# A change to a kernel

A Trainium2 kernel in raw Bass. Each change is traced through the code before it is run; then its result is given, and at the end why.

## The inputs

From the reference program:

~~~python
kernel_name = 'mk_conv_attn_hybrid_d2_conv_nhwc512_r4_5d5030'
~~~

The reference program's inputs, by name, type and shape:

~~~text
x: float32 [4, 16, 16, 128]
L0_conv_ln_g: float32 [128]
L0_conv_ln_b: float32 [128]
L0_conv_wq: float32 [128, 128]
L0_conv_bq: float32 [128]
L0_conv_wv: float32 [128, 128]
L0_conv_bv: float32 [128]
L0_conv_dw_w: float32 [128, 1, 7, 7]
L0_conv_dw_b: float32 [128]
L0_conv_pw_w: float32 [2, 128, 1, 1]
L0_conv_mq_w: float32 [128, 128]
L0_conv_mq_b: float32 [128]
L0_conv_mk_w: float32 [128, 128]
L0_conv_mk_b: float32 [128]
L0_conv_mv_w: float32 [128, 128]
L0_conv_mv_b: float32 [128]
L0_conv_mo_w: float32 [128, 128]
L0_conv_mo_b: float32 [128]
L0_conv_mlp_w: float32 [128, 128]
L0_conv_mlp_b: float32 [128]
L1_attn_w_qkv: float32 [384, 128]
L1_attn_w_proj: float32 [128, 128]
L1_attn_b_proj: float32 [128]
L1_ffn_Wq: float32 [512, 128]
L1_ffn_bq: float32 [512]
L1_ffn_ln_g: float32 [64]
L1_ffn_ln_b: float32 [64]
L1_ffn_keys0: float32 [64, 32]
L1_ffn_keys1: float32 [64, 32]
L1_ffn_expert_down: float32 [4096, 128]
L1_ffn_expert_up: float32 [4096, 128]
~~~

## The kernel

This version passes the check below. Parts that the changes do not touch are left out, as marked.

~~~python
from contextlib import ExitStack
import concourse.bass as bass
from concourse import mybir
ALU = mybir.AluOpType
ACT = mybir.ActivationFunctionType
X = mybir.AxisListType.X
F32 = mybir.dt.float32
F16 = mybir.dt.float16
BF16 = mybir.dt.bfloat16
U16 = mybir.dt.uint16
P = 128
B = 4
SIDE = 16
C = 128
NT = 2
N = NT * P
H = 8
DH = C // H
KS = 7
PADDED = SIDE + 6
G8 = 8
NP_ = G8 * G8
SEG = 16
# ... lines 24 to 26 left out
E = 128
LN_EPS = 1e-5
MARK = -3.0e38
LARGE = 3.0e38
# ... lines 31 to 36 stand in the diff
SLOT_SUMS = [
    (1, 1, 1, 53, -1, 8),
    (9, 9, 1, 43, -3, 4),
    (13, 13, 1, 29, -5, 2),
# ... lines 41 to 46 left out
SLOTS = 27
HC = 4
KC = HC * SLOTS
NCH = H // HC
# ... lines 51 to 57 stand in the diff
    "F6a": ["O0", "aT"],
    "F6b": ["msa"],
    "F7": ["zT", "mlp"],
    "F8": ["tT", "k1", "q1", "v1"],
    "F9a": ["route"],
# ... lines 63 to 66 left out
    "F11b": ["proj", "fT"],
}
EXPERT_JOBS = {
    "NS": ["keys"],
    "N0a": ["Q0", "Q1"],
    "N0b": ["qsT0", "S2_00", "S2_01", "qsT1", "S2_10", "S2_11", "norm"],
    "N1_0": [], "N1_1": [], "N1_2": [], "N1_3": [],
    "N2a": [], "N2b": [], "N2c": [],
# ... lines 75 to 81 stand in the diff
EXPERT_BANKS = [4, 5, 6, 7]
SLOT = ["N0a", "F5", "N0b", "A0", "F6a", "A1", "N1_0", "F6b", "N1_1", "A2", "F7", "N1_2", "F8", "N1_3", "A3", "F9a",
        "N2a", "A4", "F9b", "N2b", "F9c", "N2c", "F10", "N3a", "F11a", "N3b", "F11b", "N4", "N5", "N6"]
def schedule():
    out = [(s, 0) for s in ("A0", "A1", "A2", "A3", "NS", "A4")]
    for b in range(B + 1):
        for s in SLOT:
            image = {"N": b - 1, "F": b, "A": b + 1}[s[0]]
# ... lines 90 to 103 left out
WEIGHTS_A = [("ident", 128), ("wq", 128), ("lng", 128), ("lnb", 128), ("vecs", 8), ("pw", 2), ("refs", 2),
             ("iota", 16), ("hm", 8), ("dw", 49), ("wv2", 256), ("mq", 128), ("mk", 128), ("mv", 128),
# ... lines 106 to 109 left out
VEC = {n: i for i, n in enumerate(["lng", "lnb", "bq", "bv", "dwb", "mqb", "mkb"])}
# ... lines 111 to 116 left out
def build(nc, x_in, wa_in, wb_in, rows_in, out):
# ... lines 118 to 123 left out
    with ctx:
        def sb(name, shape, dt=F32):
            return ctx.enter_context(nc.sbuf_tensor(name, [P] + list(shape), dt))
        def sem(name):
            return ctx.enter_context(nc.semaphore(name))
# ... lines 129 to 135 stand in the diff
        ones = sb("ones", [P])
        def A(n):
            at, k = offA[n]
            return wa[:, at:at + k]
# ... lines 140 to 142 left out
        def vec(n):
            at = offA["vecs"][0] + VEC[n]
            return wa[:, at:at + 1]
        ident = A("ident")
        hm = A("hm")
        x_sb = sb("x_sb", [B, NT, C])
        stats = sb("stats", [4, NT, 6])
        mv = sb("mv", [4, NT, 2])
        veps = sb("veps", [4, NT])
        rstd = sb("rstd", [4, NT])
# ... lines 153 to 158 stand in the diff
        tanh_ = sb("tanh_", [2])
        crd = sb("crd", [3, 2])
        hatw = sb("hatw", [3, 2, SIDE])
        Wp = sb("Wp", [SIDE, SIDE])
        WTs = sb("WTs", [NT, NP_])
        ips = sb("ips", [C])
        vT = sb("vT", [2, NP_])
        khT = sb("khT", [NP_])
        vBD0 = sb("vBD0", [2, 4, 2, DH + 1])
        kBD0 = sb("kBD0", [2, H, NP_])
# ... lines 169 to 193 left out
        bias = sb("bias", [NT * H, 2, SEG])
# ... lines 195 to 199 left out
        onehot = sb("onehot", [HI * NCH * N], F16)
        OH = onehot[:, :].rearrange("p (n q v g) -> p n q v g", n=NCH * NT, q=4, v=HI)
# ... lines 202 to 209 left out
        S = early_part(4, 2 * Q).rearrange("p (t g e) -> p t g e", t=NT, g=2 * H)
# ... lines 211 to 213 left out
        nrm = sb("nrm", [NT * 2 * H])
# ... lines 215 to 223 left out
        cands = sb("cands", [2 * NT * H * CELLS])
        cand, candx = (cands[:, i * NT * H * CELLS:(i + 1) * NT * H * CELLS].rearrange(
            "p (g c) -> p g c", g=NT * H) for i in range(2))
        candm = cand
        lom = cands[:, 0:LO * NCH * N // 2].bitcast(F16).rearrange("p (l n) -> p l n", l=LO)
        c8 = sb("c8", [NT * H, 2, 8])
# ... lines 230 to 237 stand in the diff
        wn = sb("wn", [NT * H, SLOTS])
        W2 = sb("W2", [2, NCH * N], F16)
        eT = sb("eT", [3, NCH * N], U16)
        YTs = W2[:, :, :].rearrange("p s n -> p (s n)")[:, 0:2 * N].bitcast(F32)
# ... lines 242 to 258 left out
        x_loaded = [sem(f"x_loaded{b}") for b in range(B)]
        wa_loaded = sem("wa_loaded")
        wb_loaded = sem("wb_loaded")
# ... lines 262 to 268 stand in the diff
        xln_ready = sem("xln_ready")
        hatw_ready = sem("hatw_ready")
        kbd0_ready = sem("kbd0_ready")
# ... lines 272 to 307 left out
        def full(eng, job, b):
            k, n = jobs[job, b]
            eng.wait_ge(bank_full[k], n)
            return psum[k]
        def freed(ins, job, b):
            ins.then_inc(bank_free[jobs[job, b][0]], 1)
        def read_out(eng, job, b):
            k, n = jobs[job, b]
            eng.wait_ge(bank_free[k], n)
        def chained(eng, semaphore):
            count = [0]
            def link(ins):
                count[0] += 1
                ins.then_inc(semaphore, 1)
                eng.wait_ge(semaphore, count[0])
            return link
        def sampling_free(eng, b):
            if b >= 1:
                read_out(eng, "kh", b - 1)
                read_out(eng, "vh", b - 1)
            if b >= 2:
                read_out(eng, "O0", b - 2)
        def front_free(eng, b):
            if b >= 1:
                read_out(eng, "fT", b - 1)
# ... lines 333 to 338 stand in the diff
        @block.sync
        def _(sp):
            sp.dma_start(x_sb[:, 0, :, :], x_in[0]).then_inc(x_loaded[0], 16)
            sp.dma_start(wa[:, :], wa_in).then_inc(wa_loaded, 16)
# ... lines 343 to 352 left out
        def _(pe):
            def take(job, b):
                k, n = jobs[job, b]
                if n > 1:
                    pe.wait_ge(bank_free[k], n - 1)
                return psum[k]
            def done(ins, job, b):
                ins.then_inc(bank_full[jobs[job, b][0]], 1)
            def transposes(job, b, pairs):
                o = take(job, b)
                for at, src in pairs:
                    k, m = src.shape
                    last = nc.tensor.transpose(o[0:m, at:at + k], src, ident[0:k, 0:k])
                done(last, job, b)
            mm = nc.tensor.matmul
            def A0(b):
                pass
            def A1(b):
                p = b % 2
                if b == 0:
                    pe.wait_ge(wa_loaded, 16)
# ... lines 374 to 376 left out
                o = take("qimg", b)
                for s in range(NT):
                    c = slice(s * P, s * P + P)
                    mm(o[:, c], xln[:, s, :], A("wq"), start=True, stop=False)
                    last = mm(o[:, c], ones[0:1, :], bq_row[0:1, :], start=False, stop=True)
                done(last, "qimg", b)
                o = take("qT", b)
                last = mm(o[:, 0:N], A("wq"), xln[:, :, :], start=True, stop=True)
                done(last, "qT", b)
                read_out(pe, "qT", b)
# ... lines 387 to 403 stand in the diff
                p = b % 2
                pe.wait_ge(hatw_ready, b + 1)
                Wf = Wp[0:NP_, :, :].rearrange("p a b -> p (a b)")
                transposes("WT", b, [(s * NP_, Wf[:, s * P:s * P + P]) for s in range(NT)])
                read_out(pe, "WT", b)
                o = take("interp", b)
                for s in range(NT):
                    last = mm(o[0:NP_, 0:C], WTs[:, s, :], x_sb[:, b, s, :], start=(s == 0), stop=(s == NT - 1))
                done(last, "interp", b)
                read_out(pe, "interp", b)
                o = take("vT", b)
                wv2 = A("wv2").rearrange("p (u n) -> p u n", u=2)
                for u in range(2):
                    last = mm(o[:, 0:NP_], wv2[0:NP_, u, :], ips[0:NP_, u:C:2], start=(u == 0), stop=(u == 1))
                done(last, "vT", b)
            def A4(b):
# ... lines 420 to 423 left out
                o = take("kh", b)
                done(mm(o[:, 0:NP_], A("mk"), vT[:, 0, :], start=True, stop=True), "kh", b)
                o = take("vh", b)
                mm(o[:, 0:C], vT[:, :, :], A("mv"), start=True, stop=False)
                done(mm(o[:, 0:C], ones3[0:3, :], row3("mvb"), start=False, stop=True), "vh", b)
            def F5(b):
# ... lines 430 to 432 left out
                for t in range(NT):
                    o = take(f"S0_{t}", b)
                    done(mm(o[:, :], qhT[:, b % 2, t * P:t * P + P], kBD0[:, b % 2, :, :], start=True, stop=True),
# ... lines 436 to 439 left out
                E0 = A("E0")
                for j in range(2):
                    o = take(f"P0_{j}", b)
                    for i in range(2):
                        hp = 2 * j + i
                        mm(o[:, i * N:i * N + N], kBD0[:, b % 2, 2 * hp:2 * hp + 2, :], qhT[:, b % 2, :],
                           start=True, stop=False)
                        last = mm(o[:, i * N:i * N + N], E0[0:H, hp * P:hp * P + P], negMT[0:H, :],
                                  start=False, stop=True)
                    done(last, f"P0_{j}", b)
            def F6a(b):
# ... lines 451 to 453 left out
                o = take("O0", b)
                for t in range(NT):
                    for hp in range(4):
                        at = (t * H + 2 * hp) * (DH + 1)
                        last = mm(o[:, at:at + 2 * (DH + 1)], PT0[:, hp, t * P:t * P + P], vBD0[:, b % 2, hp, :, :],
                                  start=True, stop=True)
                done(last, "O0", b)
                read_out(pe, "O0", b)
                transposes("aT", b, [(t * P, att[:, t, :]) for t in range(NT)])
            def F6b(b):
                read_out(pe, "aT", b)
                o = take("msa", b)
                for t in range(NT):
                    c = slice(t * P, t * P + P)
                    mm(o[:, c], attT[:, c], A("mo"), start=True, stop=False)
                    last = mm(o[:, c], ones3[0:3, :], row3("mob"), start=False, stop=True)
                done(last, "msa", b)
            def F7(b):
# ... lines 472 to 475 left out
                o = take("mlp", b)
# ... lines 477 to 481 left out
            def F8(b):
# ... lines 483 to 497 left out
            def F9a(b):
# ... lines 499 to 518 left out
            def F10(b):
                read_out(pe, "bT", b)
                for h in range(H):
# ... lines 522 to 526 left out
                    done(last, job, b)
            def F11a(b):
                read_out(pe, "v1", b)
                o = take("O1", b)
                for h in range(H):
                    read_out(pe, f"P1_{h}", b)
                    for t in range(NT):
                        at = (t * H + h) * (DH + 1)
                        for kc in range(NT):
                            last = mm(o[:, at:at + DH + 1], PT1[:, h, kc, t * P:t * P + P], vA[:, kc, h, :],
                                      start=(kc == 0), stop=(kc == NT - 1))
                done(last, "O1", b)
                read_out(pe, "O1", b)
                transposes("a1T", b, [(t * P, att[:, t, :]) for t in range(NT)])
            def F11b(b):
                read_out(pe, "a1T", b)
                o = take("proj", b)
                for t in range(NT):
                    c = slice(t * P, t * P + P)
                    mm(o[:, c], attT[:, c], Bw("wproj"), start=True, stop=False)
                    last = mm(o[:, c], ones3[0:3, :], row3("bproj"), start=False, stop=True)
                done(last, "proj", b)
                pe.wait_ge(hat_ready[3], b + 1)
                transposes("fT", b, [(t * P, hat[:, 3, t, :]) for t in range(NT)])
            def NS(b):
                pe.wait_ge(kn_ready, 1)
                transposes("keys", b, [(0, kn[0:NK, :])])
            def N0a(b):
# ... lines 555 to 558 left out
                for t in range(NT):
                    o = take(f"Q{t}", b)
                    mm(o[:, :], fT[:, p, t * P:t * P + P], WqC[:, :], start=True, stop=False)
                    done(mm(o[:, :], ones3[0:3, :], row3("fbq"), start=False, stop=True), f"Q{t}", b)
            def N0b(b):
                if b == 0:
                    pe.wait_ge(KB_ready, 1)
                for t in range(NT):
# ... lines 567 to 569 left out
                    for j in range(2):
                        o = take(f"S2_{t}{j}", b)
                        for i in range(2):
                            last = mm(o[:, i * 256:i * 256 + 256], qsT[:, t, 2 * j + i, :], KB[:, :],
                                      start=True, stop=True)
                        done(last, f"S2_{t}{j}", b)
                pe.wait_ge(sqT_ready, NT * (b + 1))
                o = take("norm", b)
                for t in range(NT):
                    for c in range(4):
                        at = t * 2 * H + 4 * c
                        last = mm(o[:, at:at + 4], sqT[:, t, c, :], Bw("hm32"), start=True, stop=True)
                done(last, "norm", b)
            def N3a(b):
                pe.wait_ge(slots_ready, b + 1)
                for job, src in (("wT", wn[:, :, :]), ("eT", slots[:, 1, :, :])):
                    transposes(job, b, [((c * NT + t) * P,
                                         src[:, t * H + c * HC:t * H + (c + 1) * HC, :].rearrange("p h s -> p (h s)"))
                                        for c in range(NCH) for t in range(NT)])
            def N4(b):
                p = b % 2
                downR = Bw("downR").rearrange("p (l m) -> p l m", l=LO)
                for j in range(2):
                    o = take(f"I{j}", b)
                    for i in range(2):
                        last = mm(o[:, i * N:i * N + N], downR[:, 2 * j + i, :], fT[:, p, :], start=True, stop=True)
                    done(last, f"I{j}", b)
            def N5(b):
                pe.wait_ge(onehot_dve_ready, b + 1)
                pe.wait_ge(onehot_pool_ready, b + 1)
# ... lines 600 to 625 stand in the diff
            do = {"A1": A1, "A2": A2, "A3": A3, "A4": A4, "F5": F5, "F6a": F6a, "F6b": F6b, "F7": F7, "F8": F8, "F9a":
                  F9a, "F9b": F9b, "F9c": F9c, "F10": F10, "F11a": F11a, "F11b": F11b, "NS": NS, "N0a": N0a, "N0b":
                  N0b, "N3a": N3a, "N4": N4, "N5": N5, "N6": N6}
            for s, b in steps:
                if s in do:
                    do[s](b)
        @block.scalar
        def _(ac):
            fn = nc.scalar.activation
            link = chained(ac, act_chain)
            def A1(b):
                sampling_free(ac, b)
                if b == 0:
                    ac.wait_ge(wa_loaded, 16)
                    ac.wait_ge(preset, 1)
                o = full(ac, "qimg", b)
                inner = qpad[:, 3:3 + SIDE, 3:3 + SIDE]
                freed(fn(inner, o[:, 0:N].rearrange("p (a b) -> p a b", b=SIDE), ACT.Identity), "qimg", b)
                o = full(ac, "qT", b)
                freed(fn(qT[:, :].rearrange("p (c s) -> p s c", s=2),
                         o[:, 0:N].rearrange("p (s c) -> p s c", s=2), ACT.Identity, bias=vec("bq")), "qT", b)
                o = full(ac, "qhT", b)
# ... lines 648 to 655 stand in the diff
                p = b % 2
                o = full(ac, "WT", b)
                freed(fn(WTs[:, :, :], o[:, 0:NT * NP_].rearrange("p (s n) -> p s n", s=NT), ACT.Identity), "WT", b)
                o = full(ac, "interp", b)
                freed(fn(ips[0:NP_, :], o[0:NP_, 0:C], ACT.Identity), "interp", b)
                o = full(ac, "vT", b)
                freed(fn(vT[:, :, :], o[:, 0:NP_].unsqueeze(1).broadcast_to([P, 2, NP_]), ACT.Identity,
                         bias=vec("bv")), "vT", b)
            def A4(b):
                p = b % 2
                o = full(ac, "kh", b)
                freed(fn(khT[:, :], o[:, 0:NP_], ACT.Identity, bias=vec("mkb")), "kh", b)
                o = full(ac, "vh", b)
                for r in range(2):
                    q = slice(NP_ * r, NP_ * r + NP_)
                    last = fn(vBD0[q, b % 2, :, r, 0:DH],
                              o[q, 0:C].rearrange("p (a r d) -> p a r d", a=4, r=2)[:, :, r, :], ACT.Identity)
                freed(last, "vh", b)
            def F5(b):
                front_free(ac, b)
                o = full(ac, "mT", b)
                freed(fn(negMT[0:H, :], o[0:H, 0:N], ACT.Identity), "mT", b)
                for j in range(2):
                    o = full(ac, f"P0_{j}", b)
                    freed(fn(PT0[:, 2 * j:2 * j + 2, :], o[:, :].rearrange("p (i n) -> p i n", i=2), ACT.Exp),
                          f"P0_{j}", b)
            def F6a(b):
                p = b % 2
                o = full(ac, "aT", b)
                freed(fn(attT[:, :], o[:, 0:N], ACT.Identity), "aT", b)
            def F7(b):
                p = b % 2
                o = full(ac, "zT", b)
                freed(fn(zT[:, :], o[:, 0:N], ACT.Identity, bias=vec("lnb"), scale=vec("lng")), "zT", b)
                o = full(ac, "mlp", b)
                freed(fn(gl[:, :, :], o[:, 0:N].rearrange("p (t c) -> p t c", t=NT), ACT.Gelu), "mlp", b)
            def F8(b):
                p = b % 2
                o = full(ac, "tT", b)
                freed(fn(tlT[:, :], o[:, 0:N], ACT.Identity), "tT", b)
                o = full(ac, "q1", b)
                freed(fn(q1P[:, :, :], o[:, :].rearrange("p (j n) -> p j n", j=2), ACT.Identity), "q1", b)
                o = full(ac, "v1", b)
                freed(fn(vA[:, :, :, 0:DH], o[:, 0:N].rearrange("p (t h d) -> p t h d", t=NT, h=H), ACT.Identity),
                      "v1", b)
            def F9a(b):
                o = full(ac, "route", b)
                freed(fn(rts[:, :, 0:SEG], o[:, 0:N].rearrange("p (g s) -> p g s", s=SEG), ACT.Identity),
                      "route", b)
            def F10(b):
                for h in range(H):
                    o = full(ac, f"P1_{h}", b)
                    freed(fn(PT1[:, h, :, :], o[:, :].rearrange("p (k n) -> p k n", k=NT), ACT.Exp,
                             scale=DH ** -0.5), f"P1_{h}", b)
            def F11a(b):
                o = full(ac, "a1T", b)
                freed(fn(attT[:, :], o[:, 0:N], ACT.Identity), "a1T", b)
            def F11b(b):
                stored(ac, b, 2)
                o = full(ac, "fT", b)
                freed(fn(fT[:, b % 2, :], o[:, 0:N], ACT.Identity), "fT", b)
            def N0a(b):
                for t in range(NT):
                    o = full(ac, f"Q{t}", b)
                    fn(sq[:, t, :], o[:, :], ACT.Square).then_inc(sq_ready, 1)
            def N0b(b):
                g, c = Bw("fln")[:, 0:1], Bw("fln")[:, 1:2]
                for t in range(NT):
                    o = full(ac, f"qsT{t}", b)
                    freed(fn(qsT[:, t, :, :], o[:, :].rearrange("p (c n) -> p c n", c=4), ACT.Identity,
                             scale=g, bias=c), f"qsT{t}", b)
                    read_out(ac, f"qsT{t}", b)
                    fn(sqT[:, t, :, :], qsT[:, t, :, :], ACT.Square).then_inc(sqT_ready, 1)
                    for j in range(2):
                        o = full(ac, f"S2_{t}{j}", b)
                        freed(fn(S[:, t, 8 * j:8 * j + 8, :], o[:, :].rearrange("p (l e) -> p l e", e=NK),
                                 ACT.Identity), f"S2_{t}{j}", b)
# ... lines 733 to 739 stand in the diff
                fn(ab[:, :, :, :], dv[:, :, :, :], ACT.Exp).then_inc(ab_ready, 1)
            def N3a(b):
                if b >= 1:
                    ac.wait_ge(onehot_dve_ready, b)
# ... lines 744 to 746 left out
                o = full(ac, "wT", b)
                link(fn(W2[0:KC, 0, :], o[0:KC, :], ACT.Copy))
                o = full(ac, "eT", b)
# ... lines 750 to 756 stand in the diff
                        for t in range(NT):
                            src = o[:, i * N + t * P:i * N + t * P + P].rearrange("p (q g) -> p g q", q=4)
                            last = fn(act[:, t, :, :, 2 * j + i], src, ACT.Gelu)
                    freed(last, f"I{j}", b)
            def N6(b):
                o = full(ac, "Y", b)
                freed(fn(YTs[:, :], o[:, 0:N], ACT.Identity), "Y", b)
            do = {"A1": A1, "A2": A2, "A3": A3, "A4": A4, "F5": F5, "F6a": F6a, "F7": F7, "F8": F8, "F9a": F9a, "F10":
                  F10, "F11a": F11a, "F11b": F11b, "N0a": N0a, "N0b": N0b, "N2c": N2c, "N3a": N3a, "N4": N4, "N6": N6}
            for s, b in steps:
                if s in do:
                    do[s](b)
        @block.vector
        def _(dve):
            v = nc.vector
            link = chained(dve, dve_chain)
            def layernorm(k, src, b):
# ... lines 774 to 780 left out
                v.tensor_scalar(veps[:, k, :], mv[:, k, :, 1], LN_EPS, None, ALU.add).then_inc(var_ready[k], 1)
                dve.wait_ge(rstd_ready[k], b + 1)
                for t in range(NT):
                    last = v.tensor_scalar(hat[:, k, t, :], src[:, t, :], mv[:, k, t, 0:1],
                                           rstd[:, k, t:t + 1], ALU.subtract, ALU.mult)
                last.then_inc(hat_ready[k], 1)
            def A0(b):
# ... lines 788 to 800 stand in the diff
                link(v.tensor_scalar(crd[n, 1, :], crd[n, 0, :], 1.0, 4.0, ALU.add, ALU.mult))
                link(v.tensor_scalar(crd[n, 2, :], crd[n, 1, :], 1.0, 0.5 * (SIDE - 1), ALU.add, ALU.mult))
                link(v.tensor_tensor(hatw[n, 0, :, :], A("iota")[n, :].unsqueeze(1).broadcast_to([NP_, 2, SIDE]),
                                     crd[n, 2, :].unsqueeze(2).broadcast_to([NP_, 2, SIDE]), ALU.subtract))
                link(v.scalar_tensor_tensor(hatw[n, 1, :, :], hatw[n, 0, :, :], -1.0, hatw[n, 0, :, :],
                                            ALU.mult, ALU.min))
                link(v.tensor_scalar(hatw[n, 2, :, :], hatw[n, 1, :, :], 1.0, 0.0, ALU.add, ALU.max))
                v.tensor_tensor(Wp[n, :, :], hatw[n, 2, 1, :].unsqueeze(2).broadcast_to([NP_, SIDE, SIDE]),
                                hatw[n, 2, 0, :].unsqueeze(1).broadcast_to([NP_, SIDE, SIDE]),
                                ALU.mult).then_inc(hatw_ready, 1)
            def A4(b):
                p = b % 2
                read_out(dve, "kh", b)
                v.tensor_tensor(kBD0[:, b % 2, :, :], khT[:, :].unsqueeze(1).broadcast_to([P, H, NP_]),
                                hm.unsqueeze(2).broadcast_to([P, H, NP_]), ALU.mult).then_inc(kbd0_ready, 1)
            def F5(b):
                front_free(dve, b)
                for t in range(NT):
                    o = full(dve, f"S0_{t}", b)
                    freed(v.tensor_reduce(negM[:, t, :], o[:, :].rearrange("p (h k) -> p h k", h=H), X, ALU.max,
# ... lines 821 to 824 left out
            def normalize(job, k, b):
                p = b % 2
                o = full(dve, job, b)
                ov = o[:, 0:NT * H * (DH + 1)].rearrange("p (g d) -> p g d", d=DH + 1)
                link(v.reciprocal(rec[:, k, :], ov[:, :, DH]))
                freed(v.tensor_tensor(att[:, :, :].rearrange("p t (h d) -> p (t h) d", d=DH), ov[:, :, 0:DH],
                                      rec[:, k, :].unsqueeze(2).broadcast_to([P, NT * H, DH]), ALU.mult), job, b)
            def F6a(b):
                normalize("O0", 0, b)
            def F6b(b):
                o = full(dve, "msa", b)
                freed(v.tensor_tensor(z[:, :, :], o[:, 0:N].rearrange("p (t c) -> p t c", t=NT),
                                      x_sb[:, b, :, :], ALU.add), "msa", b)
                read_out(dve, "msa", b)
                layernorm(1, z[:, :, :], b)
            def F7(b):
                p = b % 2
                read_out(dve, "mlp", b)
                v.tensor_tensor(t0[:, :, :], gl[:, :, :], z[:, :, :], ALU.add).then_inc(t0_ready, 1)
                dve.wait_ge(t0_ready, b + 1)
                layernorm(2, t0[:, :, :], b)
            def F8(b):
# ... lines 847 to 849 left out
                freed(v.tensor_tensor(kE[:, :, :], o[:, :].rearrange("p (j n) -> p j n", j=2),
                                      Bw("Epat").unsqueeze(1).broadcast_to([P, 2, N]), ALU.add), "k1", b)
                read_out(dve, "k1", b)
                link(v.tensor_reduce(cent[:, :, :], kE[:, :, :].rearrange("p j (s n) -> p j s n", n=SEG), X, ALU.add))
                v.tensor_tensor(centBD[:, :, :].rearrange("p (j h) s -> p j h s", j=2),
                                cent[:, :, :].unsqueeze(2).broadcast_to([P, 2, 4, SEG]),
                                Bw("hm32").unsqueeze(1).unsqueeze(3).broadcast_to([P, 2, 4, SEG]),
                                ALU.mult).then_inc(centbd_ready, 1)
            def F9a(b):
# ... lines 859 to 865 left out
                link(v.tensor_scalar(pen[:, :, :], rtm[:, :, 0:SEG], 0.5 * MARK, HIDE, ALU.is_gt, ALU.mult))
            def F9b(b):
                for t in range(NT):
                    for i in range(4):
                        job = f"S1_{t}{i}"
                        o = full(dve, job, b)
                        freed(v.tensor_reduce(segmax[:, t * H + 2 * i:t * H + 2 * i + 2, :],
                                              o[:, :].rearrange("p (g n) -> p g n", n=SEG), X, ALU.max), job, b)
# ... lines 874 to 885 left out
            def F11b(b):
# ... lines 887 to 893 left out
            def NS(b):
# ... lines 895 to 898 left out
                link(v.tensor_tensor(ksq[k, :], keys[k, :], keys[k, :], ALU.mult))
                link(v.tensor_reduce(kss[k, 0, :], ksq[k, :].rearrange("p (a d) -> p a d", a=4), X, ALU.add))
                v.tensor_scalar(kss[k, 1, :], kss[k, 0, :], 1e-24, None, ALU.max).then_inc(kss_ready, 1)
                dve.wait_ge(kinv_ready, 1)
                v.tensor_tensor(kn[k, :].rearrange("p (a d) -> p a d", a=4),
                                keys[k, :].rearrange("p (a d) -> p a d", a=4),
                                kss[k, 2, :].unsqueeze(2).broadcast_to([NK, 4, 32]), ALU.mult).then_inc(kn_ready, 1)
                for i, (src, n) in enumerate(((Bw("Wq"), P), (rows[0:3, offR["fbq"][0]:NR], 3))):
                    sv = src.rearrange("p (h q) -> p h q", h=H)
                    link(v.tensor_reduce(wmean[0:n, i, :], sv, X, ALU.add))
                    last = v.scalar_tensor_tensor(sv, wmean[0:n, i, :].unsqueeze(2).broadcast_to([n, H, QD]),
                                                  -1.0 / QD, sv, ALU.mult, ALU.add)
# ... lines 911 to 914 left out
                r, pick = slice(0, 3), Bw("pick")
# ... lines 916 to 919 left out
                link(v.tensor_scalar(rrest[r, 1, :], rparts[r, 0, :], pick[r, 0:1], None, ALU.mult))
                link(v.scalar_tensor_tensor(rrest[r, 0, :], rparts[r, 1, :], pick[r, 1:2], rrest[r, 1, :],
                                            ALU.mult, ALU.add))
                v.scalar_tensor_tensor(rows3[r, :], rparts[r, 2, :], pick[r, 2:3], rrest[r, 0, :],
                                       ALU.mult, ALU.add).then_inc(rows3_ready, 1)
                link(v.memset(KB[:, :], 0.0))
                o = full(dve, "keys", b)
                for i in range(4):
                    q = slice(32 * i, 32 * i + 32)
# ... lines 929 to 932 left out
            def N0a(b):
                for t in range(NT):
                    dve.wait_ge(sq_ready, NT * b + t + 1)
                    link(v.tensor_reduce(ssq[:, t, 0, :], sq[:, t, :].rearrange("p (h q) -> p h q", h=H), X, ALU.add))
                    v.tensor_scalar(ssq[:, t, 1, :], ssq[:, t, 0, :], 1.0 / QD, LN_EPS, ALU.mult,
                                    ALU.add).then_inc(qvar_ready, 1)
                for t in range(NT):
                    dve.wait_ge(qrstd_ready, NT * b + t + 1)
                    o = full(dve, f"Q{t}", b)
                    freed(v.tensor_tensor(qn[:, t, :].rearrange("p (h q) -> p h q", h=H),
                                          o[:, :].rearrange("p (h q) -> p h q", h=H),
                                          qrstd[:, t, :].unsqueeze(2).broadcast_to([P, H, QD]), ALU.mult),
# ... lines 945 to 947 left out
            def top_keys(b, i):
                t, half = i // 2, i % 2
                lists = slice(8 * half, 8 * half + 8)
# ... lines 951 to 964 left out
                    v.max_index(it[:, g, 0:8], vt[:, g, 0:8], sv[:, g, :])
                    last = v.max_index(it[:, g, 8:16], vt[:, g, 8:16], sx[:, g, :])
                return last
# ... lines 968 to 978 stand in the diff
                dve.wait_ge(inv_ready, b + 1)
                dve.wait_ge(i16_ready, b + 1)
                v.tensor_tensor(v16[:, :, :, :].rearrange("p g a k -> p (g a) k"),
                                vraw[:, :, :, :].rearrange("p g a k -> p (g a) k"),
                                inv[:, :].unsqueeze(2).broadcast_to([P, NT * 2 * H, TOP]),
                                ALU.mult).then_inc(v16_ready, 1)
                dve.wait_ge(v16_ready, b + 1)
                for i0, r, c, at in CELL_BLOCKS:
                    last = v.tensor_tensor(cand[:, :, at:at + r * c].rearrange("p g (r c) -> p g r c", r=r),
                                           v16[:, :, 0, i0:i0 + r].unsqueeze(3).broadcast_to([P, NT * H, r, c]),
                                           v16[:, :, 1, 0:c].unsqueeze(2).broadcast_to([P, NT * H, r, c]), ALU.add)
# ... lines 990 to 1003 left out
            def N2c(b):
                dve.wait_ge(we_ready, b + 1)
                n = NT * H * CELLS
                if b >= 1:
                    dve.wait_ge(slots_ready, b)
                link(v.scalar_tensor_tensor(
                    wem[:, :, :, :].rearrange("p a g c -> p a (g c)"),
                    candm[:, :, :].rearrange("p g c -> p (g c)").unsqueeze(1).broadcast_to([P, 2, n]), MARK,
                    we[:, :, :, :].rearrange("p a g c -> p a (g c)"), ALU.is_equal, ALU.mult))
                link(v.tensor_reduce(zs[:, 0, :], wem[:, 0, :, :], X, ALU.add))
                link(v.reciprocal(zs[:, 1, :], zs[:, 0, :]))
# ... lines 1015 to 1021 stand in the diff
                                ALU.bitwise_and).then_inc(eT_ready, 1)
                o = full(dve, "wT", b)
                dve.wait_ge(act_chain, b + 1)
                freed(v.tensor_tensor(W2[0:KC, 1, :], o[0:KC, :], W2[0:KC, 0, :], ALU.subtract), "wT", b)
                dve.wait_ge(eT_ready, b + 1)
                for lo in range(LO):
                    last = v.tensor_scalar(lom[0:KC, lo, :], eT[0:KC, 1, :], float(lo), None, ALU.is_equal)
                link(last)
                read_out(dve, "wT", b)
                for lo in range(LO):
# ... lines 1032 to 1038 stand in the diff
                read_out(dve, "I0", b)
                read_out(dve, "I1", b)
# ... lines 1041 to 1053 stand in the diff
                o = full(dve, "YT", b)
                ins = v.tensor_tensor(outs[:, :, :], o[:, 0:N].rearrange("p (t c) -> p t c", t=NT),
                                      t1[:, p, :, :], ALU.add)
# ... lines 1057 to 1063 stand in the diff
            for s, b in steps:
                if s in do:
                    do[s](b)
        @block.gpsimd
        def _(pool):
            g_ = nc.gpsimd
            link = chained(pool, pool_chain)
            g_.memset(mhalf[:, :], -0.5)
            g_.memset(ones[:, :], 1.0)
            g_.memset(qpad[:, :, :], 0.0)
            g_.memset(rts[:, :, :], LARGE)
            g_.memset(bias[:, :, :, :], 0.0)
            g_.memset(ones3[:, :], 1.0)
            link(g_.memset(vBD0[:, :, :, :, :], 0.0))
            for r in range(2):
                link(g_.memset(vBD0[NP_ * r:NP_ * r + NP_, :, :, r, DH:DH + 1], 1.0))
            g_.memset(vA[:, :, :, DH:DH + 1], 1.0).then_inc(preset, 1)
            pool.wait_ge(preset, 1)
            def inverse_root(k, b):
                p = b % 2
                pool.wait_ge(var_ready[k], b + 1)
                g_.tensor_tensor(rstd[:, k, :], veps[:, k, :], mhalf[:, 0:NT], ALU.pow)\
                    .then_inc(rstd_ready[k], 1)
            def A0(b):
                sampling_free(pool, b)
                inverse_root(0, b)
                if b == 0:
                    pool.wait_ge(wa_loaded, 16)
                pool.wait_ge(hat_ready[0], b + 1)
                link(g_.tensor_tensor(xg[:, :, :], hat[:, 0, :, :],
# ... lines 1094 to 1099 stand in the diff
                inverse_root(2, b)
            def F8(b):
                front_free(pool, b)
                read_out(pool, "k1", b)
                g_.tensor_tensor(kBD1[:, :, :].rearrange("p (j h) n -> p j h n", j=2),
                                 kE[:, :, :].unsqueeze(2).broadcast_to([P, 2, 4, N]),
                                 Bw("hm32").unsqueeze(1).unsqueeze(3).broadcast_to([P, 2, 4, N]),
                                 ALU.mult).then_inc(kbd1_ready, 1)
            def F11b(b):
                inverse_root(3, b)
            def NS(b):
                k = slice(0, NK)
                pool.wait_ge(kss_ready, 1)
                g_.tensor_tensor(kss[k, 2, :], kss[k, 1, :], mhalf[k, 0:4], ALU.pow).then_inc(kinv_ready, 1)
                pool.wait_ge(wb_loaded, 16)
                qm = Bw("qmask")
                for q in range(4):
                    last = g_.tensor_scalar(upM[:, q, :, :].rearrange("p l c -> p (l c)"), Bw("upR"), qm[:, q:q + 1],
                                            None, ALU.mult)
                last.then_inc(upM_ready, 1)
            def N0a(b):
# ... lines 1121 to 1135 stand in the diff
                for s, (src, ready, op) in enumerate(((ab, ab_ready, ALU.mult), (if_, if_ready, ALU.add))):
                    pool.wait_ge(ready, b + 1)
                    for i0, r, c, at in CELL_BLOCKS:
                        last = g_.tensor_tensor(
                            we[:, s, :, at:at + r * c].rearrange("p g (r c) -> p g r c", r=r),
                            src[:, :, 0, i0:i0 + r].unsqueeze(3).broadcast_to([P, NT * H, r, c]),
                            src[:, :, 1, 0:c].unsqueeze(2).broadcast_to([P, NT * H, r, c]), op)
# ... lines 1143 to 1149 left out
                for at, c, step, n in SLOT_COPIES:
                    g_.tensor_copy(dst[:, :, at:at + n], src[:, :, c:c + step * (n - 1) + 1:step])
                for at, c, step, c2, step2, n in SLOT_SUMS:
                    end = c2 + step2 * (n - 1) - 1
                    last = g_.tensor_tensor(dst[:, :, at:at + n], src[:, :, c:c + n], src[:, :, c2:end:step2], ALU.add)
                link(last)
                g_.tensor_tensor(wn[:, :, :], slots[:, 0, :, :],
                                 zs[:, 2, :].unsqueeze(2).broadcast_to([P, NT * H, SLOTS]), ALU.mult)\
# ... lines 1158 to 1169 stand in the diff
                    do[s](b)
def kernel(**inputs):
    import numpy as np
# ... lines 1173 to 1176 left out
    def bc(v, n=P):
        return np.broadcast_to(v.reshape(1, -1), (n, v.size))
# ... lines 1179 to 1183 left out
    pos = np.arange(NP_)
    ref = ((np.arange(G8, dtype=f) + f(0.5)) * f(2.0 / G8) - f(1.0)).astype(f)
    heads = (ch[:, None] // DH == np.arange(H)[None, :]).astype(f)
    col0 = np.arange(H * NP_)
    E0 = (np.arange(P)[:, None] == (col0 // NP_)[None, :]).astype(f)
# ... lines 1189 to 1191 left out
    quarter = (ch[:, None] // HI == np.arange(4)[None, :]).astype(f) / f(W_SCALE)
# ... lines 1193 to 1197 left out
    downR = np.broadcast_to(down.reshape(HI, LO, C).transpose(2, 1, 0)[:, :, None, :], (C, LO, 4, HI))
    upR = np.broadcast_to(up.reshape(1, HI, LO * C), (4, HI, LO * C))
    k0, k1 = a["L1_ffn_keys0"], a["L1_ffn_keys1"]
    A = {"ident": np.eye(P, dtype=f), "wq": a["L0_conv_wq"], "lng": bc(a["L0_conv_ln_g"]),
         "lnb": bc(a["L0_conv_ln_b"]), "vecs": vecs, "pw": a["L0_conv_pw_w"].reshape(2, C)[::-1].T,
         "refs": pad(np.stack([ref[pos % G8], ref[pos // G8]], axis=1)), "iota": bc(np.arange(SIDE, dtype=f)),
         "hm": heads, "dw": a["L0_conv_dw_w"].reshape(C, KS * KS),
         "wv2": pad(wv.reshape(2, NP_, C).transpose(1, 0, 2).reshape(NP_, 2 * C)),
# ... lines 1206 to 1215 left out
    arrays = {
        "x": np.ascontiguousarray(a["x"].reshape(B, NT, P, C).transpose(0, 2, 1, 3)),
        "wa": np.ascontiguousarray(np.concatenate([A[n] for n, _ in WEIGHTS_A], axis=1)),
# ... lines 1219 to 1229 left out
~~~

## The check

Each version is built for the chip and then run in the instruction-level simulator with its race detector on. The run must end, and the outputs must be finite and agree with the reference within bounds. A version can fail by a data race, a semaphore race, a deadlock, NaN or inf, wrong values, a read of memory that it has not written, or a refusal by the build. The simulator fills memory that was never written with NaN and refuses most reads of bytes that still belong to an earlier tile.

## Change 1, to the kernel above

~~~diff
--- before.py
+++ after.py
@@ -31,6 +31,8 @@
 HIDE = -1.0e30
 LO = 4
 HI = E // LO
+CONV_DVE = 3
+POOL_HI = 3
 W_SCALE = 2.0 ** 15
 CELL_BLOCKS = [(0, 1, 16, 0), (1, 1, 8, 16), (2, 2, 5, 24), (4, 4, 3, 34), (8, 8, 1, 46)]
 CELLS = 54
@@ -51,7 +53,7 @@
 FRONT_JOBS = {
     "A0": [],
     "A1": ["qimg", "qT", "qhT"],
-    "A2": ["conv", "offs"],
+    "A2": ["offs"],
     "A3": ["WT", "interp", "vT"],
     "A4": ["kh", "vh"],
     "F5": ["S0_0", "S0_1", "mT", "P0_0", "P0_1"],
@@ -75,7 +77,7 @@
     "N3a": ["wT", "eT"],
     "N3b": [],
     "N4": ["I0", "I1"],
-    "N5": ["G00", "G01", "G10", "G11"],
+    "N5": ["G0", "G1"],
     "N6": ["Y", "YT"],
 }
 FRONT_BANKS = [0, 1, 2, 3]
@@ -129,7 +131,6 @@
         wa = sb("wa", [NA])
         wb = sb("wb", [NB])
         bq_row = sb("bq_row", [C])
-        diag = sb("diag", [KS * KS, P])
         KB = sb("KB", [2 * 2 * NK])
         upM = sb("upM", [4, LO, C])
         mhalf = sb("mhalf", [2 * NT * H])
@@ -153,6 +154,8 @@
         hat = sb("hat", [4, NT, C])
         xln = sb("xln", [NT, C])
         qpad = sb("qpad", [PADDED, PADDED])
+        taps = sb("taps", [NP_, KS, KS])
+        conv = sb("conv", [NP_])
         qT = sb("qT", [N])
         qhT = sb("qhT", [2, N])
         osb = sb("osb", [NP_])
@@ -230,8 +233,8 @@
         weights = sb("weights", [LO * NCH * N])
         we = weights[:, 0:2 * NT * H * CELLS].rearrange("p (a g c) -> p a g c", a=2, g=NT * H)
         R = weights[:, :].bitcast(F16).rearrange("p (s l n) -> p s l n", s=2, l=LO)
-        masked = sb("masked", [NT * 32 * 2 * 4 * LO])
-        prod = masked[:, :].rearrange("p (t g s e) -> p t g s e", t=NT, g=32, s=2)
+        masked = sb("masked", [2 * NT * H * CELLS])
+        prod = masked[:, 0:NT * 32 * 4 * LO].rearrange("p (t g e) -> p t g e", t=NT, g=32)
         wem = masked[:, 0:2 * NT * H * CELLS].rearrange("p (a g c) -> p a g c", a=2, g=NT * H)
         zs = sb("zs", [3, NT * H])
         slots = sb("slots", [2, NT * H, SLOTS])
@@ -262,7 +265,9 @@
         bq_loaded = sem("bq_loaded")
         rows_loaded = sem("rows_loaded")
         preset = sem("preset")
-        diag_ready = sem("diag_ready")
+        taps_pool_ready = sem("taps_pool_ready")
+        conv_ready = sem("conv_ready")
+        osb_ready = sem("osb_ready")
         var_ready = [sem(f"var_ready{k}") for k in range(4)]
         rstd_ready = [sem(f"rstd_ready{k}") for k in range(4)]
         hat_ready = [sem(f"hat_ready{k}") for k in range(4)]
@@ -333,6 +338,17 @@
         def stored(eng, b, back):
             if b >= back:
                 eng.wait_ge(out_stored, 16 * (b - back + 1))
+        def conv_rows(eng, first, last):
+            dw = A("dw").rearrange("p (a b) -> p a b", a=KS)
+            tv = taps[:, :, :, :].rearrange("p (y x) a b -> p y x a b", y=G8)
+            for ky in range(first, last):
+                for kx in range(0, KS, 2):
+                    n = min(2, KS - kx)
+                    q = qpad[:, ky:ky + 15:2, kx:kx + 16].rearrange("p y (x r) -> p y x r", r=2)[:, :, :, 0:n]
+                    ins = eng.tensor_tensor(tv[:, :, :, ky, kx:kx + n], q,
+                                            dw[:, ky, kx:kx + n].unsqueeze(1).unsqueeze(1).broadcast_to(
+                                                [P, G8, G8, n]), ALU.mult)
+            return ins
         def hi_view(e):
             return e[0:KC, 2, :].rearrange("p (n q g) -> p n q g", n=NCH * NT, q=4)
         block = ctx.enter_context(nc.Block())
@@ -387,17 +403,7 @@
                 o = take("qhT", b)
                 done(mm(o[:, 0:N], A("mq"), qT[:, :], start=True, stop=True), "qhT", b)
             def A2(b):
-                p = b % 2
-                if b == 0:
-                    pe.wait_ge(diag_ready, 1)
-                read_out(pe, "qimg", b)
-                o = take("conv", b)
-                for tap in range(KS * KS):
-                    ky, kx = tap // KS, tap % KS
-                    last = mm(o[:, 0:NP_], diag[:, tap, :], qpad[:, ky:ky + 15:2, kx:kx + 15:2],
-                              start=(tap == 0), stop=(tap == KS * KS - 1))
-                done(last, "conv", b)
-                read_out(pe, "conv", b)
+                pe.wait_ge(osb_ready, b + 1)
                 o = take("offs", b)
                 done(mm(o[0:NP_, 0:2], osb[:, :], A("pw"), start=True, stop=True), "offs", b)
             def A3(b):
@@ -600,26 +606,24 @@
                 OHv = OH[0:KC, :, :, :, :].rearrange("p n q v g -> p n g (q v)")
                 Rv = R[0:KC, :, :, :].rearrange("p s l (c t q g) -> p c t g s q l", c=NCH, t=NT, g=32)
                 for t in range(NT):
-                    for j in range(2):
-                        o = take(f"G{t}{j}", b)
-                        for g in range(16):
-                            for c in range(NCH):
-                                last = mm(o[:, g * 32:g * 32 + 32], OHv[:, c * NT + t, 16 * j + g], Rv[:, c, t, 16 * j + g],
-                                          start=(c == 0), stop=(c == NCH - 1))
-                        done(last, f"G{t}{j}", b)
+                    o = take(f"G{t}", b)
+                    for g in range(32):
+                        for c in range(NCH):
+                            for s in range(2):
+                                last = mm(o[:, g * 16:g * 16 + 16], OHv[:, c * NT + t, g], Rv[:, c, t, g, s],
+                                          start=(c == 0 and s == 0), stop=(c == NCH - 1 and s == 1))
+                    done(last, f"G{t}", b)
             def N6(b):
                 if b == 0:
                     pe.wait_ge(upM_ready, 1)
                 for t in range(NT):
-                    for j in range(2):
-                        read_out(pe, f"G{t}{j}", b)
+                    read_out(pe, f"G{t}", b)
                 o = take("Y", b)
                 ov = o[:, 0:N].rearrange("p (t q g) -> p t q g", t=NT, q=4)
                 for q in range(4):
                     for lo in range(LO):
-                        for s in range(2):
-                            last = mm(ov[:, :, q, :], upM[:, q, lo, :], prod[:, :, :, s, q * LO + lo],
-                                      start=(lo == 0 and s == 0), stop=(lo == LO - 1 and s == 1))
+                        last = mm(ov[:, :, q, :], upM[:, q, lo, :], prod[:, :, :, q * LO + lo],
+                                  start=(lo == 0), stop=(lo == LO - 1))
                 done(last, "Y", b)
                 read_out(pe, "Y", b)
                 transposes("YT", b, [(t * P, YTs[:, t * P:t * P + P]) for t in range(NT)])
@@ -648,8 +652,8 @@
                 freed(fn(qhT[:, b % 2, :], o[:, 0:N], ACT.Identity, bias=vec("mqb")), "qhT", b)
             def A2(b):
                 p = b % 2
-                o = full(ac, "conv", b)
-                freed(fn(osb[:, :], o[:, 0:NP_], ACT.Gelu, bias=vec("dwb")), "conv", b)
+                ac.wait_ge(conv_ready, b + 1)
+                fn(osb[:, :], conv[:, :], ACT.Gelu, bias=vec("dwb")).then_inc(osb_ready, 1)
                 o = full(ac, "offs", b)
                 freed(fn(tanh_[0:NP_, :], o[0:NP_, 0:2], ACT.Tanh), "offs", b)
             def A3(b):
@@ -733,7 +737,7 @@
             def N2c(b):
                 p = b % 2
                 if b >= 1:
-                    read_out(ac, "G11", b - 1)
+                    read_out(ac, "G1", b - 1)
                 ac.wait_ge(i16_ready, b + 1)
                 fn(if_[:, :, :, :], i16[:, :, :, :], ACT.Copy).then_inc(if_ready, 1)
                 ac.wait_ge(dv_ready, b + 1)
@@ -750,7 +754,7 @@
                 freed(fn(eT[0:KC, 0, :], o[0:KC, :], ACT.Copy), "eT", b)
             def N4(b):
                 if b >= 1:
-                    read_out(ac, "G11", b - 1)
+                    read_out(ac, "G1", b - 1)
                 for j in range(2):
                     o = full(ac, f"I{j}", b)
                     for i in range(2):
@@ -788,13 +792,15 @@
                 sampling_free(dve, b)
                 dve.wait_ge(x_loaded[b], 16)
                 layernorm(0, x_sb[:, b, :, :], b)
+            def A2(b):
                 if b == 0:
                     dve.wait_ge(wa_loaded, 16)
-                    v.tensor_tensor(diag[:, :, :], ident.unsqueeze(1).broadcast_to([P, KS * KS, P]),
-                                    A("dw").unsqueeze(2).broadcast_to([P, KS * KS, P]),
-                                    ALU.mult).then_inc(diag_ready, 1)
+                read_out(dve, "qimg", b)
+                conv_rows(v, 0, CONV_DVE)
+                dve.wait_ge(taps_pool_ready, b + 1)
+                v.tensor_reduce(conv[:, :], taps[:, :, :, :].rearrange("p n a b -> p n (a b)"), X,
+                                ALU.add).then_inc(conv_ready, 1)
             def A3(b):
-                p = b % 2
                 n = slice(0, NP_)
                 read_out(dve, "offs", b)
                 link(v.tensor_tensor(crd[n, 0, :], tanh_[n, :], A("refs")[n, :], ALU.add))
@@ -968,11 +974,11 @@
             def N1_0(b):
                 top_keys(b, 0)
             def N1_1(b):
+                o = full(dve, "norm", b)
+                freed(v.tensor_scalar(nrm[:, :], o[:, 0:NT * 2 * H], 1e-24, None, ALU.max), "norm", b)
                 top_keys(b, 1)
             def N1_2(b):
                 top_keys(b, 2)
-                o = full(dve, "norm", b)
-                freed(v.tensor_scalar(nrm[:, :], o[:, 0:NT * 2 * H], 1e-24, None, ALU.max), "norm", b)
             def N1_3(b):
                 top_keys(b, 3).then_inc(i16_ready, 1)
             def N2a(b):
@@ -1015,7 +1021,7 @@
                 v.tensor_scalar(zs[:, 2, :], zs[:, 1, :], W_SCALE, None, ALU.mult).then_inc(wem_ready, 1)
             def N3a(b):
                 if b >= 1:
-                    full(dve, "G11", b - 1)
+                    full(dve, "G1", b - 1)
                 read_out(dve, "eT", b)
                 v.tensor_scalar(eT[0:KC, 1, :], eT[0:KC, 0, :], LO - 1, None, ALU.bitwise_and)
                 v.tensor_scalar(eT[0:KC, 2, :], eT[0:KC, 0, :], E - LO, None,
@@ -1032,7 +1038,7 @@
                     v.tensor_tensor(R[0:KC, :, lo, :], W2[0:KC, :, :],
                                     lom[0:KC, lo, :].unsqueeze(1).broadcast_to([KC, 2, NCH * N]), ALU.mult)
             def N3b(b):
-                for hi in range(HI // 4, HI):
+                for hi in range(POOL_HI, HI):
                     last = v.tensor_scalar(OH[0:KC, :, :, hi, :], hi_view(eT), float(LO * hi), None, ALU.is_equal)
                 last.then_inc(onehot_dve_ready, 1)
             def N5(b):
@@ -1041,13 +1047,10 @@
                 if b >= 1:
                     full(dve, "Y", b - 1)
                 for t in range(NT):
-                    for j in range(2):
-                        g = slice(16 * j, 16 * j + 16)
-                        o = full(dve, f"G{t}{j}", b)
-                        freed(v.tensor_tensor(
-                            prod[:, t, g, :, :], o[:, :].rearrange("p (g s e) -> p g s e", g=16, s=2),
-                            act[:, t, g, :, :].rearrange("p g q l -> p g (q l)").unsqueeze(2).broadcast_to(
-                                [P, 16, 2, 16]), ALU.mult), f"G{t}{j}", b)
+                    o = full(dve, f"G{t}", b)
+                    freed(v.tensor_tensor(
+                        prod[:, t, :, :], o[:, :].rearrange("p (g e) -> p g e", g=32),
+                        act[:, t, :, :, :].rearrange("p g q l -> p g (q l)"), ALU.mult), f"G{t}", b)
             def N6(b):
                 p = b % 2
                 stored(dve, b, 1)
@@ -1057,7 +1060,7 @@
                 freed(ins, "YT", b)
                 read_out(dve, "YT", b)
                 v.engine_nop().then_inc(out_ready, 1)
-            do = {"A0": A0, "A3": A3, "A4": A4, "F5": F5, "F6a": F6a, "F6b": F6b, "F7": F7, "F8": F8, "F9a": F9a,
+            do = {"A0": A0, "A2": A2, "A3": A3, "A4": A4, "F5": F5, "F6a": F6a, "F6b": F6b, "F7": F7, "F8": F8, "F9a": F9a,
                   "F9b": F9b, "F9c": F9c, "F11a": F11a, "F11b": F11b, "NS": NS, "N0a": N0a, "N0b": N0b, "N1_0": N1_0,
                   "N1_1": N1_1, "N1_2": N1_2, "N1_3": N1_3, "N2a": N2a, "N2b": N2b, "N2c": N2c, "N3a": N3a, "N3b":
                   N3b, "N5": N5, "N6": N6}
@@ -1094,6 +1097,13 @@
                                       A("lng").unsqueeze(1).broadcast_to([P, NT, C]), ALU.mult))
                 g_.tensor_tensor(xln[:, :, :], xg[:, :, :],
                                  A("lnb").unsqueeze(1).broadcast_to([P, NT, C]), ALU.add).then_inc(xln_ready, 1)
+            def A2(b):
+                if b == 0:
+                    pool.wait_ge(wa_loaded, 16)
+                read_out(pool, "qimg", b)
+                if b >= 1:
+                    pool.wait_ge(conv_ready, b)
+                conv_rows(g_, CONV_DVE, KS).then_inc(taps_pool_ready, 1)
             def F6b(b):
                 inverse_root(1, b)
             def F7(b):
@@ -1121,15 +1131,15 @@
                 for t in range(NT):
                     pool.wait_ge(qvar_ready, NT * b + t + 1)
                     g_.tensor_tensor(qrstd[:, t, :], ssq[:, t, 1, :], mhalf[:, 0:H], ALU.pow).then_inc(qrstd_ready, 1)
-            def N1_2(b):
+            def N1_1(b):
                 read_out(pool, "norm", b)
                 g_.tensor_tensor(inv[:, :], nrm[:, :], mhalf[:, :], ALU.pow).then_inc(inv_ready, 1)
             def N2c(b):
                 p = b % 2
                 pool.wait_ge(v16_ready, b + 1)
                 if b >= 1:
-                    full(pool, "G11", b - 1)
-                    read_out(pool, "G11", b - 1)
+                    full(pool, "G1", b - 1)
+                    read_out(pool, "G1", b - 1)
                 vv = v16[:, :, :, :].rearrange("p g a k -> p (g a) k")
                 g_.tensor_tensor(dv[:, :, :, :].rearrange("p g a k -> p (g a) k"), vv,
                                  vv[:, :, 0:1].broadcast_to([P, 2 * NT * H, TOP]), ALU.subtract).then_inc(dv_ready, 1)
@@ -1158,12 +1168,12 @@
                     .then_inc(slots_ready, 1)
             def N3b(b):
                 if b >= 1:
-                    full(pool, "G11", b - 1)
+                    full(pool, "G1", b - 1)
                 pool.wait_ge(eT_ready, b + 1)
-                for hi in range(0, HI // 4):
+                for hi in range(0, POOL_HI):
                     last = g_.tensor_scalar(OH[0:KC, :, :, hi, :], hi_view(eT), float(LO * hi), None, ALU.is_equal)
                 last.then_inc(onehot_pool_ready, 1)
-            do = {"A0": A0, "F6b": F6b, "F7": F7, "F8": F8, "F11b": F11b, "NS": NS, "N0a": N0a, "N1_2": N1_2, "N2c":
+            do = {"A0": A0, "A2": A2, "F6b": F6b, "F7": F7, "F8": F8, "F11b": F11b, "NS": NS, "N0a": N0a, "N1_1": N1_1, "N2c":
                   N2c, "N3b": N3b}
             for s, b in steps:
                 if s in do:
~~~

### Trace

1. The hunks in order.
- Constants `CONV_DVE = 3` and `POOL_HI = 3` are added.
- Job `conv` leaves the front banks. `G00..G11` become `G0`, `G1`.
- `diag` is removed. `taps` [64,7,7] and `conv` [64] are added.
- `masked` goes to 1728 floats, and `prod` loses its s dimension.
- Semaphore `diag_ready` is replaced by `taps_pool_ready`, `conv_ready` and `osb_ready`.
- A helper `conv_rows` is added.
- PE A2 loses the 49 matmuls. PE N5 and N6 sum s in PSUM.
- ACT A2 reads `conv` from SBUF. ACT waits on `G1`.
- DVE A0 drops the diag build, and DVE A2 is new. The `norm` read moves to N1_1. N3b starts at `POOL_HI`. N5 is reshaped.
- Pool A2 is new, N1_2 becomes N1_1, and N3b covers 0..2.

2. Space. `diag` held 49*128*4 = 25088 bytes per partition. `taps` takes 64*49*4 = 12544 and `conv` takes 256. `masked` shrinks from 2*32*2*4*4 = 2048 floats to 2*16*54 = 1728. The new `prod` slice is 2*32*4*4 = 1024 floats, inside 1728. Total use falls.

3. Do the taps index legally and correctly? For ky=0, kx=0: rows `0:15:2` give 8, columns 0:16 split into x=8, r=2, so the element is qpad[2y, 2x+r] times dw[0, r]. Middle, ky=3, kx=4: column 4+2x+r pairs with tap 4+r. Last, ky=6, kx=6: rows 6..20, columns 6:22 of 22, n=min(2,1)=1. Each operand is [P,8,8,n], all in SBUF, fp32, so DVE and Pool may both use it. The 49 products per position are all written: ky 0..2 by DVE, ky 3..6 by Pool. The arithmetic matches the old stride-2 convolution.

4. Who makes qpad ready? ACT A1 ends the inner write with `freed(..., "qimg", b)`, and both new A2 bodies begin with `read_out(..., "qimg", b)`. The borders come from Pool's memset, and ACT waited on `preset` before that write. Both engines wait for `wa_loaded` before reading dw at b=0. This closes.

5. Can ACT overwrite qpad for b+1 while Pool or DVE still reads b? ACT A2(b) waits `conv_ready >= b+1`. The DVE reduce behind that increment waited `taps_pool_ready >= b+1`, set on Pool's last product. ACT A1(b+1) comes later on ACT. Closed by `ac.wait_ge(conv_ready, b + 1)`.

6. Does Pool overwrite `taps` too early? At b=1 it waits `conv_ready >= 1`, which is the reduce of image 0. At b=3 it waits 3. Closed by that wait. DVE's own rewrite at b+1 follows A3(b), whose `read_out(dve, "offs", b)` depends on ACT's tanh, then PE's matmul, then osb, then conv_ready. That chain includes completion of the earlier reduce.

7. Are `conv` and `osb` protected? DVE rewrites `conv` at b+1 after A3(b) has waited for `offs` to be freed. PE's offs matmul waited `osb_ready`, which ACT raises after reading `conv`. ACT rewrites `osb` after `full(ac, "offs", b)`, hence after the matmul read it. Both close.

8. Inside DVE A2, what orders the reduce after DVE's own products? The lines are:
`conv_rows(v, 0, CONV_DVE)`
`dve.wait_ge(taps_pool_ready, b + 1)`
`v.tensor_reduce(conv[:, :], taps[...] ..., X, ALU.add).then_inc(conv_ready, 1)`
For DVE, `conv_rows` issues 3*4 = 12 tensor_tensor instructions. The last is ky=2, kx=6, n=1, writing the 64 elements `taps[:, :, 2, 6]`. It returns `ins`, and the caller drops it: no `then_inc`, no `link`. The reduce then reads all 49 products at each position, those 12 writes included.

9. Could `taps_pool_ready` supply the missing order? It is incremented only by Pool, through `conv_rows(g_, CONV_DVE, KS).then_inc(taps_pool_ready, 1)`. Before that Pool waits for `wa_loaded`, the qimg release by ACT, and `conv_ready >= b`. At b=0 none of these comes after a DVE product; at b=3, `conv_ready >= 3` is the reduce of image 2. So the increment can reach its value with DVE's image-b products unfinished.

10. Does the in-order queue do it? The Trainium skill's VectorE page says the drain does not make a same-engine read-after-write safe, and that stale reads were measured with no semaphore between two consecutive ops. The wait here is handled by the sequencer and is no intervening engine op. The kernel treats the hazard this way elsewhere: the A3 chain wraps each step but the last in `link`, N3a does `link(last)` before `lom` is read, and N2a waits on its own `v16_ready`. The twelve products lack any such wait, so this is an unordered write and read of `taps` on every image.

11. Do the moved `norm` read and inverse root deadlock? DVE N1_1 waits for the norm matmuls, which PE issues in N0b after ACT's `sqT_ready`; all precede N1_1 in SLOT. Pool N1_1 waits for DVE's release, raised before `top_keys(b, 1)`. DVE N2a still waits `inv_ready`. The loop never closes on itself.

12. N5 and N6. Each G bank gets 32*16 = 512 columns, one full 2 KiB bank. For g=0 the four matmuls run (c,s) = (0,0), (0,1), (1,0), (1,1), with start only at the first and stop only at the last; g=31 ends at column 512. Groups are sequential on disjoint columns, so clearing bits does not harm finished sums. DVE multiplies [P,32,16] by `act`, whose (q l) order matches the Rv order. PE N6 waits for both G0 and G1 to be freed, then reads `prod[:, :, :, q*LO+lo]`. The values agree with the old sum over s.

13. Onehot split. Pool writes hi 0..2 and DVE writes 3..31, covering all 32, with both ready semaphores still waited on by PE. The `G1` waits replace the last job `G11` consistently.

14. Weighing. Layout, space, sums, bank counts and cross-engine waits hold. The one fault is the self-dependency in DVE A2, which the schedule cannot remove because its only intervening wait belongs to Pool. The first A2 should meet it, before any output is compared, so the forecast is a data race reported on `taps`.

Verdict before the run: it fails with a data race (chance of passing: 5 in 100).

### Result

The version failed with a data race.

~~~text
RaceCondition: Single-core race (core 0)
READ(taps) without proper synchronization with prior op WRITE(taps) which is DVE instruction #8, but this READ is only synchronized with DVE instructions through #7.
Prior Instruction I-2744 : DVE TensorTensor wait:S[bank_free0]>=1 out=[dt.float32@taps_set:[[3136, 128], [49, 64], [1, 2]]] in=[dt.float32@qpad_set:[[484, 128], [44, 8], [1, 16]], dt.float32@wa_set+548:[[2005, 128], [0, 8], [0, 8], [1, 2]]] op=AluOpType.mult 
Current Instruction I-2757 : DVE TensorReduce wait:S[taps_pool_ready]>=1 out=[dt.float32@conv_set:[[64, 128], [1, 64]]] in=[dt.float32@taps_set:[[3136, 128], [49, 64], [1, 49]]] op=AluOpType.add axis=AxisListType.X  update:S[conv_ready]++1
~~~

## Trying a fix

Step 10 of the trace found this fault. DVE instruction #8, reading `wa_set+548` where `dw` starts, is the ky=0, kx=0 product; `I-2757` is the `tensor_reduce`, synchronized only through #7. A wait on the last DVE product must precede it, which `link` supplies.

~~~diff
--- before.py
+++ after.py
@@ -797,5 +797,5 @@
                     dve.wait_ge(wa_loaded, 16)
                 read_out(dve, "qimg", b)
-                conv_rows(v, 0, CONV_DVE)
+                link(conv_rows(v, 0, CONV_DVE))
                 dve.wait_ge(taps_pool_ready, b + 1)
                 v.tensor_reduce(conv[:, :], taps[:, :, :, :].rearrange("p n a b -> p n (a b)"), X,
~~~

`conv_rows` returns its last product, so `link` makes DVE wait for it, and the eleven earlier ones precede it in the same queue, as with `link(last)` in N3a. The count in `link` grows with each call, so no printed DVE target shifts. Space is unchanged and the wait needs only DVE's own work. What remains is a fault hidden behind the first: the fewer jobs shift the banks, and left-out lines could depend on that. A pass is likely. Chance of passing: 86 in 100.

The patched version passed the check.

The pass confirms that a completion wait on DVE's last product closes the reported race and that no second fault appears in the check; the patched version was not run on a chip. The patch cures the fault. It adds one wait per image and gives up no part of the change, since the reduce needs those products anyway. The targets of the later `link` calls on DVE do rise; each is taken from the running count, so increments and waits stay matched, and no printed wait has a fixed target on `dve_chain`. The forecast's doubt about left-out lines was a guess, and the pass shows no such fault.

## Why change 1 failed

The deciding rule is that queue order is not completion: the message enforces it, and the Trainium skill's VectorE page states it for a same-engine read-after-write. Before the change PE summed the taps in PSUM, and ACT's `full(ac, "conv", b)` waited for the last matmul.

Harm on a chip is unclear: by that page one intervening DVE op removes the stale read, which leaves the last product exposed, and the wait on Pool may add time but guarantees nothing.

The trace in hindsight. The verdict of a data race on `taps` was right, and steps 8 to 10 decided it. One line of step 1 is false: after the change only PE N5 sums s in PSUM, while N6 has lost its s loop and sums over q's four lo terms alone, as the diff shows. This does not touch the verdict. Recounted: 3*4 = 12 DVE products, 64*49*4 = 12544 bytes for `taps`, 2*16*54 = 1728, and 32*16 = 512 columns per G bank. The message names the first product, while step 8 described the last; both belong to the same unlinked group. The patched version keeps the accesses of steps 3 to 7 and 11 to 13, and the check found no fault in them. Steps 11 and 12 leaned partly on jobs and views whose lines are left out.

To carry over. When a helper splits writes between two engines and one of them then reads the whole buffer, check for a completion wait on that engine's own writes as well as on the other engine's semaphore.
